# A change to a kernel

A Trainium2 kernel in Tile for eight cores. Each change is traced through the code before it is run; then its result is given, and at the end why.

## The inputs

From the reference program:

~~~python
kernel_name = 'mk_adaln_d2_jaxref_r8_2eeb36'
~~~

The reference program's inputs, by name, type and shape, before any split over the cores:

~~~text
L0_attn_x: bfloat16 [16, 512, 128]
L0_attn_Wq: bfloat16 [128, 512]
L0_attn_Wk: bfloat16 [128, 512]
L0_attn_Wv: bfloat16 [128, 512]
L0_attn_Wout: bfloat16 [512, 128]
L0_attn_bout: bfloat16 [128]
L0_ffn_w_gate: bfloat16 [128, 8]
L0_ffn_w_expert: bfloat16 [128, 128]
L0_ffn_b_expert: bfloat16 [128]
L0_c: bfloat16 [16, 128]
L0_wmod: bfloat16 [128, 768]
L1_attn_Wq: bfloat16 [128, 128]
L1_attn_Wk: bfloat16 [128, 128]
L1_attn_Wv: bfloat16 [128, 128]
L1_attn_bias_table: bfloat16 [255, 16]
L1_attn_ln_gamma: bfloat16 [128]
L1_attn_ln_beta: bfloat16 [128]
L1_ffn_w_router: bfloat16 [128, 8]
L1_ffn_w_gating: bfloat16 [128, 8]
L1_ffn_w_gate: bfloat16 [8, 128, 512]
L1_ffn_w_up: bfloat16 [8, 128, 512]
L1_ffn_w_down: bfloat16 [8, 512, 128]
L1_c: bfloat16 [16, 128]
L1_wmod: bfloat16 [128, 768]
~~~

## The kernel

This version passes the check below. Parts that the changes do not touch are left out, as marked.

~~~python
import numpy as np
import ml_dtypes
import concourse.bass as bass
import concourse.tile as tile
from concourse import mybir
F32 = mybir.dt.float32
BF = mybir.dt.bfloat16
AF = mybir.ActivationFunctionType
OP = mybir.AluOpType
AX = mybir.AxisListType
GROUP = [list(range(8))]
def input_shard_spec():
    return {}
def _consts():
    ident = np.eye(128, dtype=np.float32)
    ustrict = np.triu(np.ones((128, 128), np.float32), 1)
    ones = np.ones((128, 128), np.float32)
    e0 = np.zeros((128, 128), np.float32)
    e0[0, :] = 1.0
    anti = ident[::-1].copy()
    return np.concatenate([ident, ustrict, ones, e0, anti], axis=1).astype(ml_dtypes.bfloat16)
# ... lines 22 to 24 left out
        out[p, (p // 8) % 4] = 1.0
    out[:, 4:12] = 8.0 - np.arange(8)[None, :]
    out[:, 12:16] = -0.5
    return out
def cols(k):
    return slice(256 * (k // 2) + k % 2, 256 * (k // 2) + 256, 2)
# ... lines 31 to 51 stand in the diff
    def sb(self, shape, dt, name, pool=None):
# ... lines 53 to 58 stand in the diff
        return self.pp.tile(list(shape), dt, name="st", tag="st", bufs=3)
    def dma(self, out, in_, eng=None):
        return (eng or self.nc.sync).dma_start(out=out, in_=in_)
    def setup(self):
        nc, ins, v, g = self.nc, self.ins, self.nc.vector, self.nc.gpsimd
# ... lines 64 to 69 stand in the diff
        dma(cst[:], cw[:, :], nc.scalar)
        self.ident, self.ustrict, self.ones, self.e0, self.anti = (cst[:, i * 128:(i + 1) * 128] for i in range(5))
        self.wmod = [sb([128, 768], BF, f"wmod{l}") for l in range(2)]
        dma(self.wmod[0][:, 0:256], ins["L0_wmod"][:, 0:256], nc.scalar)
        pid = self.pid = nc.sync.partition_id()
        self.x0 = []
        def loadx(s):
            x0 = sb([128, 4, 128], BF, f"x0_{s}")
            src = ins["L0_attn_x"][:, :, :][bass.ds(pid + 8 * s, 1), :, :]
            dma(x0[:].rearrange("p (kk j) d -> p kk (j d)", j=2), src.rearrange("o (kk p j) d -> (o p) kk (j d)", kk=2, j=2))
            self.x0.append(x0)
        def load(name, shape, src, eng=None):
            t = sb(shape, BF, name)
            dma(t[:], src, eng)
            return t
        loadx(0)
        cc = sb([128, 4], BF, "cc")
        for l in range(2):
            src = ins[f"L{l}_c"][:, :].rearrange("(s r) d -> r d s", s=2)[bass.ds(pid, 1), :, :]
            dma(cc[:, 2 * l:2 * l + 2], src.rearrange("o d s -> (o d) s"))
        self.wq = load("wq", [128, 512], ins["L0_attn_Wq"][:, :], nc.scalar)
        self.wk = load("wk", [128, 512], ins["L0_attn_Wk"][:, :], nc.scalar)
        self.wv = load("wv", [128, 512], ins["L0_attn_Wv"][:, :])
        loadx(1)
        dma(self.wmod[0][:, 256:768], ins["L0_wmod"][:, 256:768])
        dma(self.wmod[1][:], ins["L1_wmod"][:, :])
        cw32 = nc.inline_tensor(_consts32(), name="cst_f32")
        c32 = sb([128, 16], F32, "c32")
        dma(c32[:], cw32[:, :])
        self.hmask = c32[:, 0:4]
        self.erank = c32[:, 4:12]
        rm = nc.inline_tensor(np.tril(np.ones((8, 8), np.float32), -1).reshape(8, 1, 8), name="rmask_t")
        self.rmask = sb([128, 8], F32, "rmask")
        dma(self.rmask[:], rm[:, :, :][bass.ds(pid, 1), :, :].rearrange("o a r -> (o a) r").to_broadcast([128, 8]))
        self.wout = load("wout", [128, 4, 128], ins["L0_attn_Wout"][:, :].rearrange("(c p) d -> p c d", p=128))
        self.wg0 = load("wg0", [128, 8], ins["L0_ffn_w_gate"][:, :])
        self.we0 = load("we0", [128, 128], ins["L0_ffn_w_expert"][:, :])
        def loadrow(name, n=128):
            t = sb([128, n], BF, name + "_r")
            dma(t[:], ins[name][:].unsqueeze(0).to_broadcast([128, n]))
# ... lines 110 to 112 left out
        self.w1 = {n: load(f"w1{n}", [128, 128], ins[f"L1_attn_W{n}"][:, :]) for n in "qkv"}
        tab = self.tab = sb([128, 2, 16], BF, "tab")
        g.memset(tab[:], 0.0)
        bt = ins["L1_attn_bias_table"]
        dma(tab[:, 0, :], bt[0:128, :])
        dma(tab[0:127, 1, :], bt[128:255, :])
# ... lines 119 to 121 left out
        dma(wr[:, 0:8], ins["L1_ffn_w_router"][:, :])
        dma(wr[:, 8:16], ins["L1_ffn_w_gating"][:, :])
        self.wr = wr
        self.tbrow = sb([128, 16], BF, "tbrow")
        dma(self.tbrow[:], bt[254:255, :].to_broadcast([128, 16]))
        e1 = sb([128, 4], F32, "sc_e")
        nc.scalar.activation(e1[:], cc[:], AF.Exp, scale=-1.0)
        v.tensor_scalar(e1[:], e1[:], 1.0, None, OP.add)
        v.reciprocal(e1[:], e1[:])
        self.sc = sb([128, 4], BF, "sc")
        v.tensor_tensor(self.sc[:], cc[:], e1[:], OP.mult)
        self.modP = [sb([128, 6, 2], F32, f"modP{l}") for l in range(2)]
# ... lines 134 to 140 stand in the diff
        nc, v = self.nc, self.nc.vector
        ps = self.mm([128, 6, 2])
        for i in range(a, b):
            nc.tensor.matmul(ps[:, i, :], lhsT=self.wmod[l][:, i * 128:(i + 1) * 128], rhs=self.sc[:, 2 * l:2 * l + 2], start=True, stop=True)
        m = self.modP[l]
        v.tensor_copy(m[:, a:b, :], ps[:, a:b, :])
        for i in (1, 4):
            if a <= i < b:
                v.tensor_scalar(m[:, i, :], m[:, i, :], 1.0, None, OP.add)
    def setup2(self):
        nc, ins, v, g = self.nc, self.ins, self.nc.vector, self.nc.gpsimd
        sb, dma, sc = self.sb, self.dma, self.sc
# ... lines 153 to 156 left out
        for s in range(2):
            t = sb([128, 4, 16, 9], BF, f"vaug1_{s}")
            g.memset(t[:, :, :, 8:9], 1.0)
            self.vaug1.append(t)
        self.gbP = sb([128, 2], F32, "gbP")
        self.clamp(self.gbP[:], self.modP[1][:, 5, :], [128, 2], "gbPt")
        self.woutG, self.weG, self.bias0, self.bias1, self.gg, self.gbeta = [], [], [], [], [], []
        for s in range(2):
            ps = self.mm([128, 3, 128])
            for i, (l, idx) in enumerate(((0, 2), (0, 5), (1, 2))):
                nc.tensor.matmul(ps[:, i, :], lhsT=sc[:, 2 * l + s:2 * l + s + 1].to_broadcast([128, 128]), rhs=self.wmod[l][:, idx * 128:(idx + 1) * 128], start=True, stop=True)
            raw = self.tmp([128, 3, 128], F32, "gBr")
            v.tensor_copy(raw[:], ps[:])
            yield
            gB = self.tmp([128, 3, 128], F32, "gB", 2)
            self.clamp(gB[:], raw[:], [128, 3, 128], "gBt")
            yield
            wo = sb([128, 4, 128], BF, f"woutG{s}")
            g.tensor_tensor(wo[:], self.wout[:], gB[:, 0, :].unsqueeze(1).to_broadcast([128, 4, 128]), OP.mult)
            b0 = sb([128, 128], BF, f"bias0{s}")
            g.tensor_tensor(b0[:], self.bout[:], gB[:, 0, :], OP.mult)
# ... lines 178 to 181 left out
            gg = sb([128, 128], F32, f"gg{s}")
# ... lines 183 to 192 left out
        self.w1T = {}
# ... lines 194 to 203 left out
        ps = self.mm([16, 2, 128], BF)
        for i in range(2):
            nc.tensor.transpose(ps[:, i, :], self.tab[:, i, :], self.ident)
# ... lines 207 to 213 left out
        dma(extd[:, :], ext[:])
        TB = sb([128, 16, 384], BF, "TB")
        ed = extd[:, :]
        dma(TB[:], bass.AP(ed.tensor, 0, [[1, 128], [512, 16], [1, 384]]))
        self.TB = TB
        t254p = sb([128, 4, 4, 8], BF, "t254p")
        g.tensor_copy(t254p[:], self.tbrow[:].rearrange("p (b s) -> p s b", s=4).unsqueeze(3).to_broadcast([128, 4, 4, 8]))
        self.t254p = t254p
        yield
    def clamp(self, out, in_, shape, name):
        v = self.nc.vector
        a = self.tmp(shape, F32, name + "a")
        b = self.tmp(shape, F32, name + "b")
        v.tensor_scalar(a[:], in_, 0.0, 2.0, OP.is_ge, OP.mult)
        v.scalar_tensor_tensor(b[:], in_, -1.0, in_, OP.mult, OP.max)
        v.tensor_scalar(b[:], b[:], 0.25, None, OP.max)
        v.scalar_tensor_tensor(out, a[:], -1.0, b[:], OP.add, OP.mult)
    def load_late(self, after):
        ins = self.ins
        E = mybir.EngineType
        for name, shape, src in (
            ("wg", [128, 8, 512], ins["L1_ffn_w_gate"][:, :, :].rearrange("e h f -> h e f")),
            ("wu", [128, 8, 512], ins["L1_ffn_w_up"][:, :, :].rearrange("e h f -> h e f")),
            ("wd", [128, 8, 4, 128], ins["L1_ffn_w_down"][:, :, :].rearrange("e (c p) h -> p e c h", p=128)),
        ):
            t = self.sb(shape, BF, name)
            d = self.dma(t[:], src)
            self.after(d, after)
# ... lines 242 to 282 stand in the diff
                ps = self.mm([128, 512])
                nc.tensor.matmul(ps[:], lhsT=w[:, m * 128:(m + 1) * 128], rhs=hT[:], start=True, stop=True)
                if s == 0 and m == 0 and w is self.wk:
                    nc.scalar.copy(t[:, m, :], ps[:])
                else:
                    v.tensor_copy(t[:, m, :], ps[:])
                yield
        yield from qk(0)
        for c in range(4):
            ps = self.mm([128, 512])
            nc.tensor.matmul(ps[:], lhsT=hT[:, c * 128:(c + 1) * 128], rhs=self.wv[:], start=True, stop=True)
            v.tensor_copy(self.vaug0[s][:, c, :, 0:64], ps[:].rearrange("p (h d) -> p h d", h=8))
            yield
        for m in range(1, 4):
            yield from qk(m)
    def l0_attn(self, s):
# ... lines 299 to 305 stand in the diff
            if i < 16:
                m, c = i // 4, i % 4
# ... lines 308 to 316 stand in the diff
                P = Ps.pop(i - 2)
                if c == 0:
                    acc = self.st()
                for a in range(2):
                    for k in range(4):
                        nc.tensor.matmul(acc[:, a, k * 65:k * 65 + 65], lhsT=P[:, a, cols(k)], rhs=va[:, c, 2 * m + a, :], start=(c == 0 and k == 0), stop=(c == 3), skip_group_check=True)
                if c == 3:
                    raw = self.tmp([128, 2, 4, 65], F32, "raw", 2)
                    v.tensor_copy(raw[:].rearrange("p a k d -> p a (k d)"), acc[:, :, 0:260])
                    v.reciprocal(rec[:, 2 * m:2 * m + 2, :], raw[:, :, :, 64])
                    g = nc.gpsimd if m < 3 else v
                    for a in range(2):
                        g.tensor_tensor(on[:, :, m * 128 + a * 64:m * 128 + a * 64 + 64], raw[:, a, :, 0:64], rec[:, 2 * m + a, :].unsqueeze(2).to_broadcast([128, 4, 64]), OP.mult)
            yield
# ... lines 331 to 354 stand in the diff
        for k in range(4):
            nc.tensor.matmul(ps[:, k, :], lhsT=hT[:, cols(k)], rhs=self.wg0[:], start=True, stop=True)
        sb = lambda sh, dt, n: self.sb(sh, dt, f"{n}_{s}")
        bc = lambda t: t.unsqueeze(2).to_broadcast([128, 4, 8])
        mx = sb([128, 4], F32, "r_mx")
        v.tensor_reduce(mx[:], ps[:], AX.X, OP.max)
        lm = sb([128, 4, 8], F32, "r_lm")
        v.tensor_tensor(lm[:], ps[:], bc(mx[:]), OP.subtract)
        ex = sb([128, 4, 8], F32, "r_ex")
# ... lines 364 to 387 stand in the diff
            nc.tensor.matmul(pl[:, kk:kk + 2, :], lhsT=self.ustrict, rhs=mask[:, k:k + 1, :].to_broadcast([128, 2, 8]), start=(k == 0), stop=False, skip_group_check=True)
        for k in range(2):
            nc.tensor.matmul(pl[:, 2:4, :], lhsT=self.ones, rhs=mask[:, k:k + 1, :].to_broadcast([128, 2, 8]), start=False, stop=False, skip_group_check=True)
# ... lines 391 to 416 stand in the diff
        ps = self.mm([128, 4, 128])
        for k in range(4):
            nc.tensor.matmul(ps[:, k, :], lhsT=self.h2T[s][:, cols(k)], rhs=self.weG[s][:], start=True, stop=False)
            nc.tensor.matmul(ps[:, k, :], lhsT=self.e0, rhs=self.bias1[s][:], start=False, stop=True)
        x2 = sb([128, 4, 128], F32, "x2")
# ... lines 422 to 470 stand in the diff
        scale = 128 ** -0.5
# ... lines 472 to 490 stand in the diff
                half, s2, c = units[i - 1]
                ss = 2 * half + s2
                P2 = Ps.pop(i - 1)
# ... lines 494 to 501 stand in the diff
            yield
        self.o1[s] = o1
    def l1_post(self, s):
        nc, v, g = self.nc, self.nc.vector, self.nc.gpsimd
# ... lines 506 to 524 stand in the diff
            nc.tensor.matmul(ps[:, k].rearrange("p a e -> p (a e)"), lhsT=hT[:, cols(k)], rhs=self.wr[:], start=True, stop=True)
        mx = sb([128, 4, 2], F32, "f_mx")
        v.tensor_reduce(mx[:], ps[:], AX.X, OP.max)
        lm = sb([128, 4, 2, 8], F32, "f_lm")
        v.tensor_tensor(lm[:], ps[:], mx[:].unsqueeze(3).to_broadcast([128, 4, 2, 8]), OP.subtract)
        er = sb([128, 2, 4, 8], F32, "f_er")
# ... lines 531 to 537 stand in the diff
        v.tensor_tensor(p[:], er[:, 0], er[:, 1], OP.mult)
        sp_ = sb([128, 4], F32, "f_sp")
        v.tensor_reduce(sp_[:], p[:], AX.X, OP.add)
        q = sb([128, 4], F32, "f_q")
        v.tensor_tensor(q[:], sr[:, 0], sr[:, 1], OP.mult)
        v.scalar_tensor_tensor(sp_[:], q[:], 1e-9, sp_[:], OP.mult, OP.add)
# ... lines 544 to 550 stand in the diff
        cwT = sb([8, 512], BF, "f_cwT")
        v.tensor_copy(cwT[:].rearrange("e (kk p j) -> e kk j p", kk=2, j=2), pc[:].rearrange("e (kk j) p -> e kk j p", j=2))
        cd = nc.dram_tensor(f"cwd{s}", [1, 4096], BF)
# ... lines 554 to 616 stand in the diff
~~~

## The check

Each version is built for the chip and then run in the instruction-level simulator with its race detector on. The run must end, and the outputs must be finite and agree with the reference within bounds. A version can fail by a data race, a semaphore race, a deadlock, NaN or inf, wrong values, a read of memory that it has not written, or a refusal by the build. The simulator fills memory that was never written with NaN and refuses most reads of bytes that still belong to an earlier tile. Tile gives a tile its slot at its first write; tiles of one tag take their slots in the order in which the code first writes them, while other ready work may be reordered; a deadlock over slots is found when the kernel is built. The race detector takes semaphore waits and drains, with what follows from them, as order. Queue order serves between TensorE's matmuls and transposes, except in the row-tile case below; on another engine it does not order a compute instruction's write after an earlier compute instruction's read, whatever the distance. It also counts as data races, when nothing orders them, two engines on one PSUM bank and 32-partition quadrant, reads included; two matmuls from different row tiles of one tiling mode into one bank and quadrant; and two Pool instructions in which different Q7 cores both read or both write the same 16 partitions, the cores being counted from each operand's start partition. A wait on an engine's compute instruction covers its earlier compute instructions. Most reads of SBUF or PSUM bytes last written under another tensor's name are refused, padding included.

## Change 1, to the kernel above

~~~diff
--- before.py
+++ after.py
@@ -31,21 +31,28 @@
 def chain(*gens):
     for g in gens:
         yield from g
-def merge(main, side, ratio=3, tc=None):
-    def step():
-        if tc is None:
-            return next(side, main) is main
-        with tc.high_priority():
-            return next(side, main) is main
+def merge(tc, main, *sides):
+    live = [[g, n, hp] for g, n, hp in sides]
+    def step(x):
+        if x[2]:
+            with tc.high_priority():
+                return next(x[0], main) is main
+        return next(x[0], main) is main
     for _ in main:
-        if side is not None:
-            for _ in range(ratio):
-                if step():
-                    side = None
+        for x in list(live):
+            for _ in range(x[1]):
+                if step(x):
+                    live.remove(x)
                     break
-    while side is not None:
-        if step():
-            side = None
+    while live:
+        for x in list(live):
+            for _ in range(x[1]):
+                if step(x):
+                    live.remove(x)
+                    break
+def wait(n):
+    for _ in range(n):
+        yield
 class Kern:
     def __init__(self, tc, ins, out):
         self.tc, self.nc, self.ins, self.out = tc, tc.nc, ins, out
@@ -53,6 +60,8 @@
         return (pool or self.sp).tile(shape, dt, name=name)
     def tmp(self, shape, dt, tag, bufs=1):
         return self.wp.tile(shape, dt, name=tag, tag=tag, bufs=bufs)
+    def b4(self):
+        return self.wp.tile([128, 2080], BF, name="b4", tag="b4", bufs=9)
     def mm(self, shape, dt=F32):
         return self.pp.tile(shape, dt, name="mm", tag="mm", bufs=2)
     def st(self, shape=(128, 2, 512), dt=F32):
@@ -64,6 +73,11 @@
         sb, dma = self.sb, self.dma
         self.mhalf = sb([128, 4], F32, "mhalf")
         g.memset(self.mhalf[:], -0.5)
+        warm = sb([128, 512], BF, "warm")
+        v.memset(warm[:], 0.0)
+        wps = self.mm([128, 512])
+        for _ in range(12):
+            nc.tensor.matmul(wps[:], lhsT=warm[:, 0:128], rhs=warm[:], start=True, stop=True)
         nc.scalar.preload_act_table_set("exp_and_others")
         cw = nc.inline_tensor(_consts(), name="cst_bf")
         cst = sb([128, 640], BF, "cst")
@@ -134,7 +148,7 @@
         self.modcols(0, 0, 2)
         self.vaug0, self.vaug1 = [], []
         for s in range(2):
-            t = sb([128, 4, 8, 65], BF, f"vaug0_{s}")
+            t = self.b4()[:].rearrange("p (c h d) -> p c h d", c=4, h=8)
             g.memset(t[:, :, :, 64:65], 1.0)
             self.vaug0.append(t)
     def modcols(self, l, a, b):
@@ -242,41 +256,47 @@
             setattr(self, name, t)
     def after(self, a, b):
         self.tc.add_manual_dep(a.ins, b.ins.name, mybir.DependencyInfo(mybir.DependencyClass.NoSync, mybir.DependencyReason.DATA), reason="order")
-    def normalize(self, xt, name):
-        nc, v = self.nc, self.nc.vector
+    def normalize(self, xt, name, first=None):
+        nc, v, g = self.nc, self.nc.vector, self.nc.gpsimd
         st = self.sb([128, 4, 6], F32, name + "_st")
         mv = self.sb([128, 4, 2], F32, name + "_mv")
-        for k in range(4):
-            v.bn_stats(st[:, k, :], xt[:, k, :])
-        yield
-        for k in range(4):
-            v.bn_aggr(mv[:, k, :], st[:, k, :])
         rs = self.sb([128, 4], F32, name + "_rs")
-        g = nc.gpsimd
-        g.tensor_scalar(rs[:], mv[:, :, 1], 1e-5, None, OP.add)
-        g.tensor_tensor(rs[:], rs[:], self.mhalf, OP.pow)
-        yield
+        for z in range(2):
+            ks = slice(2 * z, 2 * z + 2)
+            for k in (2 * z, 2 * z + 1):
+                i = v.bn_stats(st[:, k, :], xt[:, k, :])
+                if first is not None:
+                    self.after(i, first)
+            for k in (2 * z, 2 * z + 1):
+                v.bn_aggr(mv[:, k, :], st[:, k, :])
+            g.tensor_scalar(rs[:, ks], mv[:, ks, 1], 1e-5, None, OP.add)
+            g.tensor_tensor(rs[:, ks], rs[:, ks], self.mhalf[:, 0:2], OP.pow)
         return rs, mv
-    def ln_mod_T(self, xt, l, s, which, name):
+    def ln_mod_T(self, xt, l, s, which, name, first=None, lat=4, on_act=False):
         nc, v = self.nc, self.nc.vector
-        rs, mv = yield from self.normalize(xt, name)
+        rs, mv = self.normalize(xt, name, first)
         xn = self.tmp([128, 4, 128], BF, "xn", 2)
         for k in range(4):
             v.tensor_scalar(xn[:, k, :], xt[:, k, :], mv[:, k, 0:1], rs[:, k:k + 1], OP.subtract, OP.mult)
-        yield
-        ps = self.mm([128, 4, 128], BF)
-        for k in range(4):
-            nc.tensor.transpose(ps[:, k, :], xn[:, k, :], self.ident)
+        yield from wait(lat)
         hT = self.sb([128, 512], BF, name + "_hT")
         m = self.modP[l]
-        v.tensor_scalar(hT[:].rearrange("d (kk p j) -> d kk j p", kk=2, j=2), ps[:].rearrange("d (kk j) p -> d kk j p", j=2), m[:, 3 * which + 1, s:s + 1], m[:, 3 * which, s:s + 1], OP.mult, OP.add)
-        yield
+        sc, sh = m[:, 3 * which + 1, s:s + 1], m[:, 3 * which, s:s + 1]
+        for kk in range(2):
+            ps = self.mm([128, 2, 128], BF)
+            for j in range(2):
+                nc.tensor.transpose(ps[:, j, :], xn[:, 2 * kk + j, :], self.ident)
+            o = hT[:, 256 * kk:256 * kk + 256].rearrange("d (p j) -> d j p", j=2)
+            if on_act and kk == 1:
+                nc.scalar.activation(o, ps[:], AF.Identity, bias=sh, scale=sc)
+            else:
+                v.tensor_scalar(o, ps[:], sc, sh, OP.mult, OP.add)
+            yield
         return hT
     def l0_pre(self, s):
         nc, v = self.nc, self.nc.vector
-        hT = yield from self.ln_mod_T(self.x0[s], 0, s, 0, f"l0a{s}")
-        qT = self.tmp([128, 4, 512], BF, "qk", 4)
-        kT = self.tmp([128, 4, 512], BF, "qk", 4)
+        hT = yield from self.ln_mod_T(self.x0[s], 0, s, 0, f"l0a{s}", self.first_exp if s else None, 4 if s else 0)
+        qT, kT = (self.b4()[:, 0:2048].rearrange("p (m t) -> p m t", m=4) for _ in range(2))
         self.q0[s], self.k0[s] = qT, kT
         def qk(m):
             for w, t in ((self.wq, qT), (self.wk, kT)):
@@ -299,7 +319,7 @@
         nc, v = self.nc, self.nc.vector
         qT, kT, va = self.q0[s], self.k0[s], self.vaug0[s]
         rec = self.rec[:, s, 0:32].rearrange("p (h k) -> p h k", k=4)
-        on = self.tmp([128, 4, 512], BF, "on0", 2)
+        on = self.b4()[:, 0:2048].rearrange("p (k f) -> p k f", k=4)
         self.on[s] = on
         Ps, acc = {}, None
         for i in range(18):
@@ -308,9 +328,9 @@
                 st = self.st()
                 for a in range(2):
                     nc.tensor.matmul(st[:, a, :], lhsT=kT[64 * a:64 * a + 64, m, c * 128:(c + 1) * 128], rhs=qT[64 * a:64 * a + 64, m, :], start=True, stop=True)
-                P = Ps[i] = self.wp.tile([128, 2, 512], BF, name="P", tag="P", bufs=6)
+                P = Ps[i] = self.wp.tile([128, 2, 512], BF, name="P", tag="P", bufs=7)
                 e = nc.scalar.activation(P[:], st[:], AF.Exp, scale=0.125)
-                if not hasattr(self, "first_exp"):
+                if self.first_exp is None:
                     self.first_exp = e
             if i >= 2:
                 m, c = (i - 2) // 4, (i - 2) % 4
@@ -331,24 +351,28 @@
     def l0_post(self, s):
         nc, v = self.nc, self.nc.vector
         on = self.on[s]
-        oT = self.tmp([128, 4, 4, 128], BF, "oT0")
+        oT = self.b4()[:, 0:2048].rearrange("p (m k t) -> p m k t", m=4, k=4)
         for m in range(4):
+            if m == 3:
+                yield from wait(2)
             ps = self.mm([128, 4, 128], BF)
             for k in range(4):
                 nc.tensor.transpose(ps[:, k, :], on[:, k, m * 128:(m + 1) * 128], self.ident)
             v.tensor_copy(oT[:, m, :, :], ps[:])
-            yield
-        ps = self.mm([128, 4, 128])
-        for k in range(4):
-            for m in range(4):
-                nc.tensor.matmul(ps[:, k, :], lhsT=oT[:, m, k, :], rhs=self.woutG[s][:, m, :], start=(m == 0), stop=False)
-            nc.tensor.matmul(ps[:, k, :], lhsT=self.e0, rhs=self.bias0[s][:], start=False, stop=True)
+            if m % 2:
+                yield
         x1 = self.sb([128, 4, 128], F32, f"x1_{s}")
-        v.tensor_tensor(x1[:], ps[:], self.x0[s][:], OP.add)
+        for z in range(2):
+            ps = self.mm([128, 2, 128])
+            for k in range(2):
+                for m in range(4):
+                    nc.tensor.matmul(ps[:, k, :], lhsT=oT[:, m, 2 * z + k, :], rhs=self.woutG[s][:, m, :], start=(m == 0), stop=False)
+                nc.tensor.matmul(ps[:, k, :], lhsT=self.e0, rhs=self.bias0[s][:], start=False, stop=True)
+            v.tensor_tensor(x1[:, 2 * z:2 * z + 2, :], ps[:], self.x0[s][:, 2 * z:2 * z + 2, :], OP.add)
         self.x1[s] = x1
         yield
     def l0_route(self, s):
-        nc, v = self.nc, self.nc.vector
+        nc, v, g = self.nc, self.nc.vector, self.nc.gpsimd
         hT = yield from self.ln_mod_T(self.x1[s], 0, s, 1, f"l0b{s}")
         self.h2T[s] = hT
         ps = self.mm([128, 4, 8])
@@ -364,24 +388,21 @@
         nc.scalar.activation(ex[:], lm[:], AF.Exp)
         sc = sb([128, 4, 8], F32, "r_sc")
         v.scalar_tensor_tensor(sc[:], lm[:], 0.0, self.erank.unsqueeze(1).to_broadcast([128, 4, 8]), OP.is_ge, OP.mult)
-        v.tensor_reduce(mx[:], sc[:], AX.X, OP.max)
+        m2 = sb([128, 4], F32, "r_m2")
+        v.tensor_reduce(m2[:], sc[:], AX.X, OP.max)
         mask = sb([128, 4, 8], BF, "r_mask")
-        v.tensor_tensor(mask[:], sc[:], bc(mx[:]), OP.is_equal)
-        pc = self.mm([128, 8])
-        for k in range(4):
-            nc.tensor.matmul(pc[:], lhsT=self.ones, rhs=mask[:, k, :], start=(k == 0), stop=(k == 3))
-        yield
+        v.tensor_tensor(mask[:], sc[:], bc(m2[:]), OP.is_equal)
+        yield from wait(2)
+        pc = self.mm([128, 5, 8])
+        for k in range(4):
+            nc.tensor.matmul(pc[:, 4, :], lhsT=self.ones, rhs=mask[:, k, :], start=(k == 0), stop=(k == 3))
         cnt = sb([128, 8], F32, "r_cnt")
-        v.tensor_copy(cnt[:], pc[:])
+        v.tensor_copy(cnt[:], pc[:, 4, :])
         every = sb([128, 8, 8], F32, "r_every")
         with self.tc.collective(replica_groups=GROUP, shared_outs=[every[:]], sems=1) as cc:
             (recv,) = cc.sems
             inc = cc.remote_dma_broadcast_einops(every[:], cnt[:], remote_sem=recv, repeat="R p f -> S p R f")
             cc.wait_inc(recv, inc, acquire=[every[:]])
-        yield
-        gate = sb([128, 4], F32, "r_gate")
-        v.tensor_reduce(gate[:], ex[:], AX.X, OP.add)
-        v.reciprocal(gate[:], gate[:])
         pl = self.mm([128, 4, 8])
         for k in range(4):
             kk = 2 * (k // 2)
@@ -391,26 +412,30 @@
             nc.tensor.matmul(pl[:, 2 * k + 1, :], lhsT=self.ident, rhs=mask[:, 2 * k, :], start=False, stop=(k == 1), skip_group_check=True)
         loc = sb([128, 4, 8], F32, "r_loc")
         v.tensor_copy(loc[:], pl[:])
+        gate = sb([128, 4], F32, "r_gate")
+        v.tensor_reduce(gate[:], ex[:], AX.X, OP.add)
+        v.reciprocal(gate[:], gate[:])
         self.route[s] = (mask, gate, loc, every)
+        yield
     def l0_ffn(self, s):
-        nc, v = self.nc, self.nc.vector
+        nc, v, g = self.nc, self.nc.vector, self.nc.gpsimd
         mask, gate, loc, every = self.route[s]
         sb = lambda sh, dt, n: self.sb(sh, dt, f"{n}_{s}")
         part = sb([128, 8, 8], F32, "r_part")
-        v.tensor_tensor(part[:], every[:], self.rmask[:].unsqueeze(2).to_broadcast([128, 8, 8]), OP.mult)
-        yield
+        g.tensor_tensor(part[:], every[:], self.rmask[:].unsqueeze(2).to_broadcast([128, 8, 8]), OP.mult)
+        if s == 0:
+            self.every0 = every
+        else:
+            g.tensor_tensor(part[:], part[:], self.every0[:], OP.add)
         off = sb([128, 8], F32, "r_off")
-        v.tensor_reduce(off[:], part[:].rearrange("p r e -> p e r"), AX.X, OP.add)
-        if s == 0:
-            tot = sb([128, 8], F32, "r_tot")
-            v.tensor_reduce(tot[:], every[:].rearrange("p r e -> p e r"), AX.X, OP.add)
-            self.tot0 = tot
-        else:
-            v.tensor_tensor(off[:], off[:], self.tot0[:], OP.add)
+        h4, h2 = sb([128, 4, 8], F32, "r_h4"), sb([128, 2, 8], F32, "r_h2")
+        g.tensor_tensor(h4[:], part[:, 0:4, :], part[:, 4:8, :], OP.add)
+        g.tensor_tensor(h2[:], h4[:, 0:2, :], h4[:, 2:4, :], OP.add)
+        g.tensor_tensor(off[:], h2[:, 0, :], h2[:, 1, :], OP.add)
+        yield from wait(2)
         v.tensor_tensor(loc[:], loc[:], off[:].unsqueeze(1).to_broadcast([128, 4, 8]), OP.add)
         kp = sb([128, 4, 8], F32, "r_kp")
         v.scalar_tensor_tensor(kp[:], loc[:], 99.5, mask[:], OP.is_lt, OP.mult)
-        yield
         fac = sb([128, 4], F32, "r_fac")
         v.tensor_reduce(fac[:], kp[:], AX.X, OP.add)
         v.tensor_tensor(fac[:], fac[:], gate[:], OP.mult)
@@ -422,49 +447,59 @@
         for k in range(4):
             v.scalar_tensor_tensor(x2[:, k, :], ps[:, k, :], fac[:, k:k + 1], self.x1[s][:, k, :], OP.mult, OP.add)
         self.x2[s] = x2
+        yield
     def l1_pre(self, s):
         nc, v, g = self.nc, self.nc.vector, self.nc.gpsimd
-        hT = yield from self.ln_mod_T(self.x2[s], 1, s, 0, f"l1a{s}")
+        hT = yield from self.ln_mod_T(self.x2[s], 1, s, 0, f"l1a{s}", None, 5, s == 0)
         q1 = self.sb([128, 512], BF, f"q1_{s}")
         k1 = self.sb([128, 512], BF, f"k1_{s}")
-        for n, t in (("q", q1), ("k", k1)):
-            ps = self.mm([128, 512])
-            nc.tensor.matmul(ps[:], lhsT=self.w1T[n][:], rhs=hT[:], start=True, stop=True)
-            v.tensor_copy(t[:], ps[:])
-        yield
-        km = self.tmp([128, 4, 512], BF, "qk", 4)
-        for i in range(4):
-            v.tensor_scalar(km[:, i, :], k1[:], self.hmask[:, i:i + 1], None, OP.mult)
+        km = self.b4()[:, 0:2048].rearrange("p (m t) -> p m t", m=4)
+        ps = self.mm([128, 512])
+        nc.tensor.matmul(ps[:], lhsT=self.w1T["q"][:], rhs=hT[:], start=True, stop=True)
+        v.tensor_copy(q1[:], ps[:])
+        ps = self.mm([128, 512])
+        nc.tensor.matmul(ps[:], lhsT=self.w1T["k"][:], rhs=hT[:], start=True, stop=True)
+        if s == 0:
+            nc.scalar.activation(km[:, 0, :], ps[:], AF.Copy, scale=self.hmask[:, 0:1])
+        else:
+            v.tensor_scalar(km[:, 0, :], ps[:], self.hmask[:, 0:1], None, OP.mult)
+        v.tensor_copy(k1[:], ps[:])
+        for i in range(1, 4):
+            g.tensor_scalar(km[:, i, :], k1[:], self.hmask[:, i:i + 1], None, OP.mult)
+        yield
         ps = self.mm([128, 4, 128])
         for c in range(4):
             nc.tensor.matmul(ps[:, c, :], lhsT=hT[:, c * 128:(c + 1) * 128], rhs=self.w1T["v"][:], start=True, stop=True)
         va = self.vaug1[s]
         v.tensor_copy(va[:].rearrange("p c h d -> p (c h) d")[:, :, 0:8], ps[:].rearrange("p c (h d) -> p (c h) d", d=8))
-        yield
+        x2b = self.sb([128, 4, 128], F32, f"x2b_{s}")
+        g.tensor_tensor(x2b[:], self.x2[s][:], self.gbeta[s][:].unsqueeze(1).to_broadcast([128, 4, 128]), OP.add)
+        bv = self.sb([128, 4, 128], BF, f"bv_{s}")
+        self.l1[s] = (q1, km, va, bv, x2b)
+    def l1_bias(self, s):
+        nc, v, g = self.nc, self.nc.vector, self.nc.gpsimd
+        q1, km, va, bv, x2b = self.l1[s]
         v254 = self.sb([128, 4, 128], BF, f"v254_{s}")
         for c in range(4):
             g.tensor_tensor(v254[:, c, :].rearrange("p (h d) -> p h d", d=8), va[:, c, :, 0:8], self.t254p[:].rearrange("p s b d -> p (s b) d"), OP.mult)
+        yield from wait(2)
         pr = self.mm([128, 2, 16, 8])
         for i in range(2):
             nc.tensor.matmul(pr[:, i], lhsT=self.anti, rhs=va[:, 2 + i, :, 0:8], start=True, stop=True)
         vr = self.sb([128, 2, 16, 8], BF, f"vr_{s}")
         v.tensor_copy(vr[:], pr[:])
-        yield
-        pb = self.mm([128, 4, 128])
-        for c in range(4):
-            nc.tensor.matmul(pb[:], lhsT=self.ones, rhs=v254[:, c:c + 1, :].to_broadcast([128, 4, 128]), start=(c == 0), stop=False, skip_group_check=True)
-        for c, u0 in ((3, 0), (2, 128)):
-            for j in range(2):
-                for hp in range(16):
-                    h = 4 * (hp % 4) + hp // 4
-                    nc.tensor.matmul(pb[:, j, hp * 8:hp * 8 + 8], lhsT=self.TB[:, h, u0 + j:u0 + 256:2], rhs=vr[:, c - 2, hp, :], start=False, stop=(c == 2 and j == 1 and hp == 15), skip_group_check=True)
-        yield
-        bv = self.sb([128, 4, 128], BF, f"bv_{s}")
-        v.tensor_copy(bv[:], pb[:])
-        yield
-        x2b = self.sb([128, 4, 128], F32, f"x2b_{s}")
-        g.tensor_tensor(x2b[:], self.x2[s][:], self.gbeta[s][:].unsqueeze(1).to_broadcast([128, 4, 128]), OP.add)
-        self.l1[s] = (q1, km, va, bv, x2b)
+        yield from wait(2)
+        for ss in range(4):
+            pb = self.mm([128, 4, 32])
+            fs = slice(32 * ss, 32 * ss + 32)
+            for c in range(4):
+                nc.tensor.matmul(pb[:], lhsT=self.ones, rhs=v254[:, c:c + 1, fs].to_broadcast([128, 4, 32]), start=(c == 0), stop=False, skip_group_check=True)
+            for c, u0 in ((3, 0), (2, 128)):
+                for j in range(2):
+                    for b in range(4):
+                        nc.tensor.matmul(pb[:, j, b * 8:b * 8 + 8], lhsT=self.TB[:, 4 * b + ss, u0 + j:u0 + 256:2], rhs=vr[:, c - 2, 4 * ss + b, :], start=False, stop=(c == 2 and j == 1 and b == 3), skip_group_check=True)
+            v.tensor_copy(bv[:, :, fs], pb[:])
+            yield
     def l1_attn(self, s):
         nc, v, g = self.nc, self.nc.vector, self.nc.gpsimd
         q1, km, va, bv, x2b = self.l1[s]
@@ -472,19 +507,17 @@
         o1 = self.tmp([128, 4, 128], F32, "o1", 2)
         rec = self.rec[:, s, 32:96].rearrange("p (z k h) -> p z k h", z=2, k=4)
         units = [(half, s2, c) for half in range(2) for s2 in range(2) for c in range(4)]
-        Ps, last, acc = {}, {}, None
+        Ps, acc = {}, None
         for i in range(17):
             if i < 16:
                 half, s2, c = units[i]
                 ss = 2 * half + s2
                 sts = [self.st() for _ in range(2)]
                 for b in range(4):
-                    mmi = nc.tensor.matmul(sts[b // 2][:, b % 2, :], lhsT=km[32 * b:32 * b + 32, ss, c * 128:(c + 1) * 128], rhs=q1[32 * b:32 * b + 32, :], start=True, stop=True)
-                    if i >= 2:
-                        self.after(mmi, last[i - 2])
+                    nc.tensor.matmul(sts[b // 2][:, b % 2, :], lhsT=km[32 * b:32 * b + 32, ss, c * 128:(c + 1) * 128], rhs=q1[32 * b:32 * b + 32, :], start=True, stop=True)
                 Ps[i] = []
                 for bp in range(2):
-                    P = self.wp.tile([128, 2, 512], BF, name="P", tag="P", bufs=6)
+                    P = self.wp.tile([128, 2, 512], BF, name="P", tag="P", bufs=7)
                     self.last_exp = nc.scalar.activation(P[:], sts[bp][:], AF.Exp, scale=scale)
                     Ps[i].append(P)
             if i >= 1:
@@ -494,8 +527,10 @@
                 if s2 == 0 and c == 0:
                     acc = self.mm([128, 4, 8, 9])
                 for b in range(4):
+                    if b == 2:
+                        yield
                     for k in range(4):
-                        last[i - 1] = nc.tensor.matmul(acc[:, k, s2 * 4 + b, :], lhsT=P2[b // 2][:, b % 2, cols(k)], rhs=va[:, c, ss * 4 + b, :], start=(s2 == 0 and c == 0 and b == 0 and k == 0), stop=(s2 == 1 and c == 3 and b == 3), skip_group_check=True)
+                        nc.tensor.matmul(acc[:, k, s2 * 4 + b, :], lhsT=P2[b // 2][:, b % 2, cols(k)], rhs=va[:, c, ss * 4 + b, :], start=(s2 == 0 and c == 0 and b == 0 and k == 0), stop=(s2 == 1 and c == 3 and b == 3), skip_group_check=True)
                 if s2 == 1 and c == 3:
                     v.reciprocal(rec[:, half], acc[:, :, :, 8])
                     v.tensor_tensor(o1[:, :, half * 64:half * 64 + 64].rearrange("p k (h d) -> p k h d", d=8), acc[:, :, :, 0:8], rec[:, half].unsqueeze(3).to_broadcast([128, 4, 8, 8]), OP.mult)
@@ -506,19 +541,20 @@
         q1, km, va, bv, x2b = self.l1[s]
         o1 = self.o1[s]
         v.tensor_tensor(o1[:], o1[:], bv[:], OP.add)
-        rs, mv = yield from self.normalize(o1, f"l1n{s}")
+        rs, mv = self.normalize(o1, f"l1n{s}")
         on = self.tmp([128, 4, 128], F32, "o1n")
         for k in range(4):
             v.tensor_scalar(on[:, k, :].rearrange("p (b s d) -> p s b d", b=4, s=4), o1[:, k, :].rearrange("p (s b d) -> p s b d", b=4, s=4), mv[:, k, 0:1], rs[:, k:k + 1], OP.subtract, OP.mult)
-        yield
-        t = self.tmp([128, 4, 128], F32, "o1t")
-        g.tensor_tensor(t[:], on[:], self.gg[s][:].unsqueeze(1).to_broadcast([128, 4, 128]), OP.mult)
         x3 = self.sb([128, 4, 128], F32, f"x3_{s}")
-        g.tensor_tensor(x3[:], t[:], x2b[:], OP.add)
+        for k in range(4):
+            e = g if k % 2 else v
+            e.tensor_tensor(on[:, k, :], on[:, k, :], self.gg[s][:], OP.mult)
+            e.tensor_tensor(x3[:, k, :], on[:, k, :], x2b[:, k, :], OP.add)
         self.x3[s] = x3
+        yield from wait(4)
     def ffn_pre(self, s):
         nc, v, g = self.nc, self.nc.vector, self.nc.gpsimd
-        hT = yield from self.ln_mod_T(self.x3[s], 1, s, 1, f"l1b{s}")
+        hT = yield from self.ln_mod_T(self.x3[s], 1, s, 1, f"l1b{s}", None, 5)
         sb = lambda sh, dt, n: self.sb(sh, dt, f"{n}_{s}")
         ps = self.mm([128, 4, 2, 8])
         for k in range(4):
@@ -531,7 +567,6 @@
         nc.scalar.activation(er[:, 0], lm[:, :, 0, :], AF.Exp)
         e = nc.scalar.activation(er[:, 1], lm[:, :, 1, :], AF.Exp, scale=10.0)
         self.last_sm = e
-        yield
         sr = sb([128, 2, 4], F32, "f_sr")
         v.tensor_reduce(sr[:], er[:], AX.X, OP.add)
         p = sb([128, 4, 8], F32, "f_p")
@@ -544,7 +579,7 @@
         v.reciprocal(sp_[:], sp_[:])
         cw = sb([128, 4, 8], BF, "f_cw")
         v.tensor_tensor(cw[:], p[:], sp_[:].unsqueeze(2).to_broadcast([128, 4, 8]), OP.mult)
-        yield
+        yield from wait(4)
         pc = self.mm([8, 4, 128], BF)
         for k in range(4):
             nc.tensor.transpose(pc[:, k, :], cw[:, k, :], self.ident)
@@ -554,63 +589,138 @@
         self.dma(cd[:, :].rearrange("o (e t) -> (o e) t", e=8), cwT[:])
         cb = self.tmp([128, 8, 512], BF, "big")
         self.dma(cb[:].rearrange("p e t -> p (e t)"), cd[:, :].to_broadcast([128, 4096]))
-        yield
-        xs = sb([128, 8, 512], BF, "f_xs")
+        self.ffn_in[s] = (hT, xs := sb([128, 8, 512], BF, "f_xs"))
+        yield from wait(6)
         for e_ in range(8):
-            g.tensor_tensor(xs[:, e_, :], cb[:, e_, :], hT[:], OP.mult)
-        self.ffn_in[s] = (hT, xs)
+            yield
+            (v if e_ % 3 == 2 else g).tensor_tensor(xs[:, e_, :], cb[:, e_, :], hT[:], OP.mult)
+    def u_pre(self, s):
+        nc, v = self.nc, self.nc.vector
+        hT, xs = self.ffn_in[s]
+        for e in range(8):
+            ut = self.b4()[:, 0:2048].rearrange("p (f t) -> p f t", f=4)
+            for f in range(4):
+                u = self.mm([128, 512])
+                nc.tensor.matmul(u[:], lhsT=self.wu[:, e, f * 128:(f + 1) * 128], rhs=xs[:, e, :], start=True, stop=True)
+                v.tensor_copy(ut[:, f, :], u[:])
+                self.ut[s, e, f] = ut
+                yield
+    def out_part(self, s, kk, acc, n):
+        nc, v = self.nc, self.nc.vector
+        w = 256 * n
+        fo = self.tmp([128, w], BF, f"fo{n}")
+        v.tensor_scalar(fo[:], acc, self.gbP[:, s:s + 1], None, OP.mult)
+        yield
+        ps = self.mm([128, 2 * n, 128], BF)
+        for k in range(2 * n):
+            nc.tensor.transpose(ps[:, k, :], fo[:, cols(k)], self.ident)
+        y = self.tmp([128, w], BF, f"y{n}")
+        v.tensor_tensor(y[:].rearrange("p (k d) -> p k d", d=128), ps[:], self.x3[s][:, 2 * kk:2 * kk + 2 * n, :], OP.add)
+        ev = self.tmp([128, 8, w], BF, "big" if n == 2 else "ev")
+        with self.tc.collective(replica_groups=GROUP, shared_outs=[ev[:]], sems=1) as cc:
+            (recv,) = cc.sems
+            inc = cc.remote_dma_broadcast_einops(ev[:], y[:], remote_sem=recv, repeat="R p f -> S p R f")
+            cc.wait_inc(recv, inc, acquire=[ev[:]])
+        for z in range(2):
+            for i in range(n):
+                r = 256 * (kk + i)
+                o = self.out[8 * s + 4 * z:8 * s + 4 * z + 4, r:r + 256, :].rearrange("r (p j) d -> p r (j d)", j=2)
+                self.dma(o, ev[:, 4 * z:4 * z + 4, 256 * i:256 * i + 256], (nc.sync, nc.scalar)[z if kk == 1 else 0])
+        yield
+    def silu(self, sg, gp):
+        i = self.nc.scalar.activation(sg[:], gp[:], AF.Silu)
+        for d in (self.last_exp, self.last_sm):
+            self.after(i, d)
     def ffn(self, s):
         nc, v, g = self.nc, self.nc.vector, self.nc.gpsimd
         hT, xs = self.ffn_in[s]
         acc = self.st()
+        pend = []
+        hs = {}
+        def down(e, fp):
+            hh = hs.pop((e, fp))
+            for a in range(2):
+                f = 2 * fp + a
+                nc.tensor.matmul(acc[:, 0, :], lhsT=self.wd[:, e, f, :], rhs=hh[:, a, :], start=(e == 0 and f == 0), stop=(e == 7 and f == 3))
         for e in range(8):
             for fp in range(2):
                 gp = self.st()
                 for a in range(2):
                     f = 2 * fp + a
                     nc.tensor.matmul(gp[:, a, :], lhsT=self.wg[:, e, f * 128:(f + 1) * 128], rhs=hT[:], start=True, stop=True)
-                sg = self.wp.tile([128, 2, 512], BF, name="sg", tag="sg", bufs=3)
-                i = nc.scalar.activation(sg[:], gp[:], AF.Silu)
-                for d in (self.last_exp, self.last_sm):
-                    self.tc.add_manual_dep(i.ins, d.ins.name, mybir.DependencyInfo(mybir.DependencyClass.NoSync, mybir.DependencyReason.DATA), reason="order")
-                for a in range(2):
-                    f = 2 * fp + a
-                    u = self.mm([128, 512])
-                    nc.tensor.matmul(u[:], lhsT=self.wu[:, e, f * 128:(f + 1) * 128], rhs=xs[:, e, :], start=True, stop=True)
-                    hh = self.wp.tile([128, 512], BF, name="hh", tag="hh", bufs=3)
-                    v.tensor_tensor(hh[:], u[:], sg[:, a, :], OP.mult)
-                    nc.tensor.matmul(acc[:, 0, :], lhsT=self.wd[:, e, f, :], rhs=hh[:], start=(e == 0 and f == 0), stop=(e == 7 and f == 3))
+                sg = self.wp.tile([128, 2, 512], BF, name="P", tag="P", bufs=7)
+                self.silu(sg, gp)
+                hh = self.wp.tile([128, 2, 512], BF, name="P", tag="P", bufs=7)
+                if (s, e, 2 * fp + 1) in self.ut:
+                    v.tensor_tensor(hh[:], self.ut[s, e, 2 * fp][:, 2 * fp:2 * fp + 2, :], sg[:], OP.mult)
+                else:
+                    for a in range(2):
+                        f = 2 * fp + a
+                        u = self.mm([128, 512])
+                        nc.tensor.matmul(u[:], lhsT=self.wu[:, e, f * 128:(f + 1) * 128], rhs=xs[:, e, :], start=True, stop=True)
+                        v.tensor_tensor(hh[:, a, :], u[:], sg[:, a, :], OP.mult)
+                hs[e, fp] = hh
+                pend.append((e, fp))
+                if len(pend) > 2:
+                    down(*pend.pop(0))
                 yield
-        fo = self.sb([128, 512], BF, f"fo_{s}")
-        v.tensor_scalar(fo[:], acc[:, 0, :], self.gbP[:, s:s + 1], None, OP.mult)
-        ps = self.mm([128, 4, 128], BF)
-        for k in range(4):
-            nc.tensor.transpose(ps[:, k, :], fo[:, cols(k)], self.ident)
-        y = self.sb([128, 512], BF, f"y_{s}")
-        v.tensor_tensor(y[:].rearrange("p (k d) -> p k d", k=4), ps[:], self.x3[s][:], OP.add)
-        ev = self.tmp([128, 8, 512], BF, "big")
-        with self.tc.collective(replica_groups=GROUP, shared_outs=[ev[:]], sems=1) as cc:
-            (recv,) = cc.sems
-            inc = cc.remote_dma_broadcast_einops(ev[:], y[:], remote_sem=recv, repeat="R p f -> S p R f")
-            cc.wait_inc(recv, inc, acquire=[ev[:]])
-        for kk in range(2):
-            o = self.out[8 * s:8 * s + 8, 256 * kk:256 * kk + 256, :].rearrange("r (p j) d -> p r (j d)", j=2)
-            self.dma(o, ev[:, :, 256 * kk:256 * kk + 256], (nc.sync, nc.scalar)[kk])
+        for p in pend:
+            down(*p)
+            yield
+        self.fin[s] = self.out_part(s, 0, acc[:, 0, :], 2)
+    def ffn_half(self, s, kk):
+        nc, v = self.nc, self.nc.vector
+        hT, xs = self.ffn_in[s]
+        tk = slice(256 * kk, 256 * kk + 256)
+        acc = self.st()
+        hs = {}
+        def down(e):
+            for f in range(4):
+                nc.tensor.matmul(acc[:, 0, 0:256], lhsT=self.wd[:, e, f, :], rhs=hs[e][:, f, :], start=(e == 0 and f == 0), stop=(e == 7 and f == 3))
+        for e in range(8):
+            gp = self.st([128, 4, 256])
+            for f in range(4):
+                nc.tensor.matmul(gp[:, f, :], lhsT=self.wg[:, e, f * 128:(f + 1) * 128], rhs=hT[:, tk], start=True, stop=True)
+            sg = self.wp.tile([128, 4, 256], BF, name="P", tag="P", bufs=7)
+            self.silu(sg, gp)
+            hs[e] = hh = self.wp.tile([128, 4, 256], BF, name="P", tag="P", bufs=7)
+            for a in range(2):
+                u = self.mm([128, 2, 256])
+                for f in range(2):
+                    ff = 2 * a + f
+                    nc.tensor.matmul(u[:, f, :], lhsT=self.wu[:, e, ff * 128:(ff + 1) * 128], rhs=xs[:, e, tk], start=True, stop=True)
+                v.tensor_tensor(hh[:, 2 * a:2 * a + 2, :], u[:], sg[:, 2 * a:2 * a + 2, :], OP.mult)
+                yield
+            if e >= 2:
+                down(e - 2)
+        down(6)
+        down(7)
+        yield
+        self.fin[s, kk] = self.out_part(s, kk, acc[:, 0, 0:256], 1)
     def run(self):
         tc = self.tc
         with tc.sbuf_pool(name="sp", bufs=1) as self.sp, tc.sbuf_pool(name="wp", bufs=1) as self.wp, tc.psum_pool(name="pp", bufs=1) as self.pp:
             self.x1, self.x2, self.x3, self.h2T, self.route, self.l1, self.ffn_in, self.on, self.o1, self.q0, self.k0 = ({} for _ in range(11))
             self.rec = self.sb([128, 2, 96], F32, "rec")
-            self.setup()
-            pre = self.l0_pre(0)
-            for _ in range(8):
-                next(pre)
-            merge(self.l0_attn(0), chain(pre, self.l0_pre(1), self.setup2()), 2)
-            self.load_late(self.first_exp)
-            merge(self.l0_attn(1), chain(self.l0_post(0), self.l0_route(0), self.l0_ffn(0), self.l1_pre(0)), 2, tc)
-            merge(self.l1_attn(0), chain(self.l0_post(1), self.l0_route(1), self.l0_ffn(1), self.l1_pre(1)), 2, tc)
-            merge(self.l1_attn(1), chain(self.l1_post(0), self.ffn_pre(0)), 2, tc)
-            merge(self.ffn(0), chain(self.l1_post(1), self.ffn_pre(1)), 2, tc)
-            merge(self.ffn(1), None)
+            self.first_exp = None
+            self.ut, self.fin = {}, {}
+            with tc.manual_schedule(engines={mybir.EngineType.PE}):
+                self.body()
+    def body(self):
+        tc = self.tc
+        self.setup()
+        pre = self.l0_pre(0)
+        for _ in range(8):
+            next(pre)
+        merge(tc, self.l0_attn(0), (chain(pre, self.l0_pre(1), self.setup2()), 2, False))
+        self.load_late(self.first_exp)
+        merge(tc, self.l0_attn(1), (chain(self.l0_post(0), self.l0_route(0), self.l0_ffn(0), self.l1_pre(0)), 1, True))
+        merge(tc, self.l1_attn(0), (chain(self.l0_post(1), self.l0_route(1), self.l0_ffn(1), self.l1_pre(1)), 1, True), (self.l1_bias(0), 1, False))
+        merge(tc, self.l1_attn(1), (chain(self.l1_bias(1), self.l1_post(0), self.ffn_pre(0), self.u_pre(0)), 1, True))
+        merge(tc, self.ffn(0), (chain(self.l1_post(1), self.ffn_pre(1)), 1, True))
+        merge(tc, self.ffn_half(1, 0), (self.fin[0], 1, True))
+        merge(tc, self.ffn_half(1, 1), (self.fin[1, 0], 1, True))
+        for _ in self.fin[1, 1]:
+            pass
 def kernel(tc, ins, outs):
     Kern(tc, ins, outs[0]).run()
~~~

### Trace

1. Hunks, in order.
- `merge` takes several sides; `wait(n)` adds empty yields.
- `b4()` is a new tag: 2080 bf16, 9 slots.
- `setup` adds `warm` and twelve matmuls into `wps`, tag `mm`.
- `vaug0` moves into `b4`.
- `normalize` runs in halves and is no longer a generator. `ln_mod_T` uses two `mm` tiles, with ScalarE as an option.
- `q`/`k`, `on`, `oT` and `km` move to `b4`. `P` grows to 7 slots.
- `l0_route` and `l0_ffn` get `m2`, `pc[:, 4, :]`, `every0` and Pool sums.
- `l1_pre` is split, and `l1_bias` works in four strips.
- `l1_attn` drops the `last` edges and yields at `b == 2`.
- `l1_post` and `ffn_pre` are regrouped.
- `u_pre`, `out_part`, `silu` and `ffn_half` are new; `sg` and `hh` join tag `P`.
- `run` fixes PE order with `manual_schedule`.

2. Generator plumbing. `next(x[0], main) is main` uses the main generator as its sentinel, and `list(live)` is a copy, so removal is safe. `pre` is advanced 8 times: with `lat=0` there are 2 yields from the two `kk`, 2 from `qk(0)` and 4 from the V chunks. `l0_attn(0)` therefore starts with m = 0 of q and k and all four V chunks written. At i=4 it reads m=1; `qk(1)` fills two yields, done after the first main trip at ratio 2. `self.first_exp if s else None` is evaluated when `l0_pre(1)` first runs, after main's first trip set it. `fin[0]`, `fin[1, 0]` and `fin[1, 1]` are each set by a merge that has ended before they are read. `(hT, xs := sb(...))` is a legal tuple.

3. `b4` slots: can a first write wait for a release that comes later in the code? First writes begin with vaug0_0, vaug0_1, q0, k0; then on_0, q1 and k1 during `l0_attn(0)`. That is 7 live. `oT` of s=0 and `on_1` follow once vaug0_0, q0 and k0 are finished with. `km0` meets at most vaug0_1, q1, k1 and on_1. `oT` of s=1 and `km1` come with most slots free. In `u_pre(0)` eight `ut` tiles are written: even if `km1` were counted as still live, 8 + 1 = 9 at most. `ut` e=7 needs nothing from `ffn(0)`. Even under strict rotation, `km1` as tile 11 sits in slot 2, and the `ut` tiles take 3 to 8, 0 and 1. It fits.

4. `b4` bytes. V uses 4·8·65 = 2080, all written by the memset of column 64 and the copies of 0:64. The others write and read `[:, 0:2048]` only: q and k four m's, `on` eight head strips, `oT` four m's, `km` index 0 plus 1 to 3, `ut` four f's. The 32-element tail is never read through those views, so no byte is read under an earlier name.

5. Tag `P`, 7 slots. `l1_attn` holds 2 from i-1 and 2 from i. In `ffn`, at trip n, `hh` n-2 and n-1 are pending with `sg` and `hh` n: 4 live; `down` pops when the list reaches 3, and the tail loop clears it. In `ffn_half`, e=2 holds `hh` 0, 1 and 2 plus `sg`, then `down(0)`; the last calls are `down(6)` and `down(7)`. `[128,4,256]` and `[128,2,512]` are equal in size. No first write needs a later release.

6. Tags `mm` (2 banks) and `st` (3 × 2 banks), with PE in code order. `l1_attn`'s `acc` holds one `mm` for eight units, leaving one for the sides. Does any side hold an `mm` across a yield, or need two at once? `ln_mod_T` drains each `ps` before its yield; `l0_route` drains `ps`, then `pc` into `cnt`, then `pl`; `l1_bias` drains `pr` and each `pb`; `u_pre` copies each `u`. Every drain's inputs stand earlier in the code. For `st`, old `acc` plus `gp` plus the new `acc`, first written in `down(0)` after the third `gp`, is at most three, and `fo` reads the old one after main's first yield.

7. Row tiles. `mmi` lost its edge to `last[i - 2]`. The operand rows `32 * b` make four row tiles; `sts[b // 2][:, b % 2, :]` gives each its own 2 KiB bank. A later user of the slot follows the exp that read it, and that exp waited for the matmuls, so ordering does not rest on the queue. `wps` is never read, but its next PE writer also has K=128, the same row tile.

8. One bank read by two engines: `nc.scalar.activation(km[:, 0, :], ps[:], AF.Copy, ...)` and `v.tensor_copy(k1[:], ps[:])`. The Trainium skill's PSUM page makes even read against read a collision. Both reads are of one tile, and Tile's bank tracker serializes two engines on one bank within a tensor. In `ln_mod_T` the ScalarE and VectorE halves read separate `ps` tiles, hence separate banks. Pool's `km` 1 to 3 read `k1` in SBUF, as Pool must.

9. Accumulation. `pb`: the first ones-matmul starts over all 4·32 columns, so the `TB` matmuls add. With hp = 4ss+b, the former h = 4·(hp%4)+hp//4 becomes 4b+ss, as written. `x1`'s two groups per bank run one after the other, so the second `start` clears only bits no longer needed. `pc[:, 4, :]` is written and read alone.

10. Values. For s=1 the sum over eight ranks of `part + every0` equals the former offset plus `tot0`; 8→4→2→1 covers every rank once. `hT` blocks `"d (p j) -> d j p"` from chunks 2kk+j match the old view. `out_part` with n=1 uses `cols(0)` and `cols(1)` inside 256 columns, x3 chunks 2kk and 2kk+1, and rows 256·kk; n=2 covers rows 0 and 256. `down` sums e 0..7, f 0..3 once each. `bv_0` is complete before `l1_post(0)`, because its merge ended earlier.

11. Collectives. `ev` has one slot for the two halves, and "big" is shared by `cb` and the first `ev`. Peers write these bytes, declared by `shared_outs` and `acquire`; Tile's collective has ready signals that peers wait for, and a ready signal follows the slot's release. `y1`'s rewrite waits for the earlier send as a tracked read.

12. Space. Dropped: q/k 16 KiB, `on0` 8, `oT0` 4, V about 8, `sg`/`hh` 9, `P` 12, `o1t` 2, `fo`/`y` 4, near 63. Added: `b4` about 37, `P` 14, `warm` 1, `ev` 4, `fo`/`y` 3, near 59. Usage does not grow. ScalarE takes `[128,1]` scale and bias pointers, so the new activations are legal there.

13. Weighing: no fault was followed to a failure. The riskiest new access is the eighth `ut` tile, closed by `bufs=9` and the earlier ends of the other `b4` tiles. Next is the two-engine read of the k `ps`, closed by tracking within the tile. The left-out lines of `setup2` leave a small doubt. The forecast is that the version passes.

Verdict before the run: it passes the check (chance of passing: 79 in 100).

### Result

The version passed the check.

## Why change 1 passed

A near version deadlocked:

~~~text
concourse.bass_interp.DeadlockException: Deadlock detected!
Tile mm_1359 (needed by I-1360, InstMatmult from kernel.py::288) is waiting for a slot of tag 'mm' (without tag= or offset=, a tile's tag is its name) of pool 'pp' (bufs=2); all of that tag's slots are held by mm_1146, mm_1231.
If the tiles on a line above must be live at the same time, raise bufs= for their tag or give some of them another tag.
Core 0, ins I-1361, InstMatmult from kernel.py::288 deadlocked waiting for instruction I-1360, InstMatmult from kernel.py::288 to start in instruction I-1361
[cut]
~~~

From that version to this one:

~~~diff
--- before.py
+++ after.py
@@ -490,17 +490,15 @@
         v.tensor_copy(vr[:], pr[:])
         yield from wait(2)
-        pb = self.mm([128, 4, 128])
-        for c in range(4):
-            nc.tensor.matmul(pb[:], lhsT=self.ones, rhs=v254[:, c:c + 1, :].to_broadcast([128, 4, 128]), start=(c == 0), stop=False, skip_group_check=True)
-        yield
-        for c, u0 in ((3, 0), (2, 128)):
-            for j in range(2):
-                for hp in range(16):
-                    h = 4 * (hp % 4) + hp // 4
-                    nc.tensor.matmul(pb[:, j, hp * 8:hp * 8 + 8], lhsT=self.TB[:, h, u0 + j:u0 + 256:2], rhs=vr[:, c - 2, hp, :], start=False, stop=(c == 2 and j == 1 and hp == 15), skip_group_check=True)
-                    if hp == 7:
-                        yield
-                yield
-        v.tensor_copy(bv[:], pb[:])
+        for ss in range(4):
+            pb = self.mm([128, 4, 32])
+            fs = slice(32 * ss, 32 * ss + 32)
+            for c in range(4):
+                nc.tensor.matmul(pb[:], lhsT=self.ones, rhs=v254[:, c:c + 1, fs].to_broadcast([128, 4, 32]), start=(c == 0), stop=False, skip_group_check=True)
+            for c, u0 in ((3, 0), (2, 128)):
+                for j in range(2):
+                    for b in range(4):
+                        nc.tensor.matmul(pb[:, j, b * 8:b * 8 + 8], lhsT=self.TB[:, 4 * b + ss, u0 + j:u0 + 256:2], rhs=vr[:, c - 2, 4 * ss + b, :], start=False, stop=(c == 2 and j == 1 and b == 3), skip_group_check=True)
+            v.tensor_copy(bv[:, :, fs], pb[:])
+            yield
     def l1_attn(self, s):
         nc, v, g = self.nc, self.nc.vector, self.nc.gpsimd
~~~

The place most easily broken is tag `mm`, with `bufs=2`, while PE runs in code order under `manual_schedule`. In `l1_attn`, `acc = self.mm([128, 4, 8, 9])` holds one slot for eight units. All side work must share the other, so no side may keep an `mm` tile across a yield, with PE work on it still to come, while another side writes one.

The near version's `l1_bias` did keep one. It filled `pb` with the ones-matmuls, yielded, and yielded again between the `TB` matmuls. The message says that `mm_1359` waits while `mm_1146` and `mm_1231` hold both slots. The message does not name the variables, but by the hunk headers its line 288 is the `nc.tensor.transpose(ps[:, j, :], ...)` of `ln_mod_T`, so `mm_1359` is a `ps` there. Only the merge around `l1_attn(0)` runs two sides. Counting its yields, `l1_bias(0)` first writes `pb` in the fifth round of the sides and drains it in the fourteenth, and the `ln_mod_T` of `l0_route(1)` asks for its `ps` in the tenth. The two holders are therefore `acc` of `l1_attn(0)` and that `pb`. The stuck matmul stands in PE order before the `pb` matmuls that would end `pb`'s life, so nothing can free a slot.

Here each strip allocates `pb`, does all its matmuls, and drains it with `v.tensor_copy(bv[:, :, fs], pb[:])` before `yield`. The kernel before the change also held `pb` over a yield, but a single side ran then, so no other side asked for a slot. The rule comes from the code and the message. The build finds the cycle, so nothing reaches a chip.

The trace in hindsight. Step 6 decided it: it asked whether any side would "hold an `mm` across a yield" and closed that with "`l1_bias` drains `pr` and each `pb`"; the near version drained its `pb` only after several yields. Step 13 ranked the eighth `ut` tile as riskiest, but the near run shows the `mm` tag was the closer edge. The slot count (`km1` plus eight `ut` is at most 9) and the space sums (63 against 59) recount correctly. The pass settles the doubt over the left-out `setup2` lines for this check. Step 11's ready signal following the slot's release rested on a guess about the builder.

To carry over. When a second side generator is merged beside a main loop that holds one of two slots of a tag, and PE order is fixed to code order, check that each side drains its tile of that tag before every yield.
